# A change to a kernel

A Trainium2 kernel in raw Bass. Each change is traced through the code before it is run; then its result is given, and at the end why.

## The inputs

From the reference program:

~~~python
kernel_name = 'mk_early_fusion_d1_tok_img768_r4_190a8d'
~~~

The reference program's inputs, by name, type and shape:

~~~text
x: float32 [32, 3, 96, 96]
txt: float32 [32, 128, 192]
L0_tok_W: float32 [192, 768]
L0_tok_b: float32 [192]
L0_tok_cls_tok: float32 [1, 1, 192]
L0_tok_pos_emb: float32 [1, 37, 192]
L0_attn_W_qkv: float32 [192, 4608]
L0_attn_b_qkv: float32 [4608]
L0_attn_W_proj: float32 [1536, 192]
L0_attn_b_proj: float32 [192]
L0_ffn_gate_w: float32 [8, 192]
L0_ffn_w13: float32 [8, 1024, 192]
L0_ffn_w2: float32 [8, 192, 512]
L0_ffn_norm_w: float32 [8, 192]
~~~

## The kernel

This version passes the check below. Parts that the changes do not touch are left out, as marked.

~~~python
from contextlib import ExitStack
import concourse.bass as bass
from concourse import mybir
F32 = mybir.dt.float32
F32R = mybir.dt.float32r
I32 = mybir.dt.int32
ALU = mybir.AluOpType
ACT = mybir.ActivationFunctionType
AXIS = mybir.AxisListType
HEADS = 8
PATCH = 16
HIDDEN = 512
TOP_K = 2
TICKS = 64
CHUNKS = 4
TILES = 4
# ... lines 17 to 23 left out
        self.before, self.first, self.each = before, first, each
# ... lines 25 to 55 left out
def build(nc, x, txt, tok_w, tok_b, cls_tok, pos_emb, w_qkv, b_qkv, w_proj, b_proj, gate_w, w13, w2, norm_w, out):
    B, C, IMG, _ = x.shape
    TXT, D = txt.shape[1:]
    GRID = IMG // PATCH
    IMG_T = GRID * GRID + 1
    S = IMG_T + TXT
    N = B * S
    E = gate_w.shape[0]
    CAP = -(-5 * TOP_K * N // (4 * E))
    D0, D1 = split(D)
# ... lines 66 to 69 left out
    SP = S + 1
    ROWS = S * HEADS
    W = HEADS * D
    ROW = D + 1 + E + 1
    TM = -(-CAP // (CHUNKS * TILES))
    TM += TM % 2
    SLOTS = CHUNKS * TILES * TM
    CN = TILES * TM
    HT = HIDDEN // 128
    ADDED = 16 * TILES * CHUNKS // 2
    KP = C * PATCH * PATCH
    KT = KP // 128
    SEQS = min(B, 16)
    RT = B // SEQS
    IR = SEQS * GRID
# ... lines 85 to 88 left out
    images_rows = nc.dram_tensor("images_rows", (B, IMG_T, D), F32, kind="Internal").ap()
# ... lines 90 to 92 left out
    with persistent:
        def sb(name, shape, dt=F32, at=None):
            return (at or persistent).enter_context(nc.sbuf_tensor(name, shape, dt))
        def sem(name):
            return persistent.enter_context(nc.semaphore(name))
        bank = [persistent.enter_context(nc.psum_tensor(f"bank{n}", [128, 512], F32)) for n in range(8)]
        ring = bank[:GB]
        score_bank = bank[5:7]
        probs_t_bank = bank[7]
        ident = sb("ident", [128, 128])
        earlier = sb("earlier", [T0, T0])
        ones = sb("ones", [T0, T0])
        expert_no = sb("expert_no", [T0, 2, E])
        slot_base = sb("slot_base", [T0, 2, E])
        dump_row = sb("dump_row", [T0, 2, TOP_K])
        real = sb("real", [T0, 2, 1])
# ... lines 109 to 132 stand in the diff
        def sa(name, shape, dt=F32):
            return sb(name, shape, dt, attention)
        wq_h = sa("wq_h", [128, 3 * W], F32R)
        wq_l = sa("wq_l", [128, 3 * W], F32R)
        wq_hl = sa("wq_hl", [128, 3 * W], F32R)
        wq_hb = sa("wq_hb", [128, 3 * W], F32R)
        wp_h = sa("wp_h", [128, HEADS, D], F32R)
        wp_l = sa("wp_l", [128, HEADS, D], F32R)
        wp_hl = sa("wp_hl", [128, HEADS, D], F32R)
        proj_bias = sa("proj_bias", [T0, D])
        gate_t = sa("gate_t", [128, 2, E])
# ... lines 144 to 163 stand in the diff
        q_l1 = sa("q_l1", [64, ROWS + 1], F32R)
# ... lines 165 to 171 left out
        v_l = sa("v_l", [T0, HEADS, 2, D], F32R)
        v_out = sa("v_out", [T0, 4, 2 * D])
        probs = sa("probs", [T0, 3, 2, SP])
        pt2_h = sa("pt2_h", [T0, 2, 2, SP], F32R)
        pt2_l = sa("pt2_l", [T0, 2, 2, SP], F32R)
        xt_h = sa("xt_h", [128, 2, SP], F32R)
        xt_l = sa("xt_l", [128, SP], F32R)
        xt_l1 = sa("xt_l1", [128, SP], F32R)
        h_in = sa("h_in", [T0, 2, D])
        h_res = sa("h_res", [T0, 2, D])
        x_norm = sa("x_norm", [T0, 2, D + D1])
        h_mid = sa("h_mid", [T0, 2, D])
        z_row = sa("z_row", [T0, 2, ROW])
# ... lines 185 to 198 left out
        base = sa("base", [T0, E])
# ... lines 200 to 204 left out
        def se(name, shape, dt=F32):
            return sb(name, shape, dt, experts)
# ... lines 207 to 209 left out
        up_l = se("up_l", [128, 2 * HT, 128], F32R)
        down_h = se("down_h", [128, HT, D], F32R)
        down_l = se("down_l", [128, HT, D], F32R)
        zs_in = se("zs_in", [TM, CHUNKS, TILES, ROW])
        zs = se("zs", [TM, 2, TILES, D + D1])
        zst_h = se("zst_h", [128, 2, 2, CN], F32R)
        zst_l = se("zst_l", [128, 2, 2, CN], F32R)
        silu = se("silu", [128, HT, CN])
        act = se("act", [128, 2, HT, CN])
# ... lines 219 to 224 stand in the diff
        h_loaded = sem("h_loaded")
# ... lines 226 to 263 left out
        ew_full = sem("ew_full")
# ... lines 265 to 270 stand in the diff
        zt_full = sem("zt_full")
# ... lines 272 to 280 left out
        y_added = [sem(f"y_added{n}") for n in range(2)]
        block = persistent.enter_context(nc.Block())
        def load_tokens(eng, dst, b, signal):
            eng.dma_start(dst[0:IMG_T, 0, :], images_rows[b]).then_inc(signal, 16)
            eng.dma_start(dst[IMG_T:T0, 0, :], txt[b, 0:T0 - IMG_T, :]).then_inc(signal, 16)
            eng.dma_start(dst[0:T1, 1, :], txt[b, T0 - IMG_T:TXT, :]).then_inc(signal, 16)
# ... lines 287 to 304 left out
        def carried(eng, row, carrier):
            cell = 1
            def wait(signal, value):
                nonlocal cell
                eng.wait_ge(signal, value)
                if not isinstance(value, int):
                    at = TICKS * row + cell
                    carrier(tick[0:1, at:at + 1])
                    cell += 1
            return wait
        def step_counter(eng, signal, wait=None):
            class Steps:
# ... lines 317 to 319 left out
                def __call__(self, ins, carry=False):
                    self.n += 1
                    ins.then_inc(signal, 1)
                    (wait if wait and carry else eng.wait_ge)(signal, self.start + self.n)
            return Steps()
        @block.sync
        def _(sp):
            def load_w(dst, src, third, signal):
                if third == 2:
                    sp.dma_start(dst, src).then_inc(signal, 16)
                    return
                to = dst.rearrange("p (n c) -> p n c", c=2 * D)
                of = src.rearrange("p (n k d) -> p n k d", k=2, d=D)
# ... lines 333 to 338 stand in the diff
                sp.dma_start(gate_t[:, 0, :], gate_cols[0:128, :]).then_inc(const_loaded, 16)
                sp.dma_start(gate_t[0:D1, 1, :], gate_cols[128:D, :]).then_inc(const_loaded, 16)
                norm_c = norm_w.rearrange("e d -> d e")
# ... lines 342 to 390 stand in the diff
                return rows[t * T0:t * T0 + (T1 if t else T0), c * 2 * D:(c + 1) * 2 * D]
# ... lines 392 to 406 left out
            def turn(i, part):
# ... lines 408 to 423 left out
                if part != "last":
# ... lines 425 to 431 stand in the diff
            store_v(0, 0, "before", 1)
            double_q(0, "before")
            def load_expert(e):
                rows = w13[e].rearrange("(t p) d -> p t d", p=128)
                sp.dma_start(up_raw[:, :, 0:D], rows).then_inc(ew_loaded, 16)
                sp.dma_start(up_raw[:, :, D:], rows[:, :, 128:D]).then_inc(ew_loaded, 16)
                sp.dma_start(down_raw[:, 0, :], w2[e, 0:128, :]).then_inc(ew_loaded, 16)
                sp.dma_start(down_raw[0:D1, 1, :], w2[e, 128:D, :]).then_inc(ew_loaded, 16)
            def load_z(e, chunks):
                for c in chunks:
                    src = slot_rows[bass.ds(e * SLOTS + c * CN, CN), :].rearrange("(t p) d -> p t d", p=TM)
                    sp.dma_start(zs_in[:, c, :, :], src).then_inc(z_loaded[c], 16)
# ... lines 444 to 449 left out
            sp.wait_ge(rows_scattered, 64 * B)
# ... lines 451 to 453 left out
            def turn3(e):
                sp.wait_ge(ew_full, e * 6 + 6)
                load_expert(e + 1)
                for c in range(CHUNKS):
                    sp.wait_ge(y_ready, e * CHUNKS + (c + 1))
                    sp.wait_ge(tokens_read, e * CHUNKS + (c + 1))
                    load_z(e + 1, [c])
            turn3(0)
            with sp.Fori(1, E - 1) as e:
                turn3(e)
            for added in y_added:
                sp.wait_ge(added, ADDED * E)
        @block.gpsimd
        def _(pool):
            wait = carried(pool, 0, lambda to: nc.gpsimd.tensor_tensor(to, tick[0:1, 0:1], tick[0:1, 0:1], ALU.add))
            step = step_counter(pool, pool_step, wait)
            nc.gpsimd.memset(ident[:], 0.0).then_inc(const_made, 1)
# ... lines 471 to 477 stand in the diff
            nc.gpsimd.affine_select(out=earlier[:], in_=earlier[:], compare_op=ALU.is_gt, fill=0.0, base=0,
                                    pattern=[[1, T0]], channel_multiplier=-1).then_inc(const_ready, 1)
            nc.gpsimd.affine_select(out=real[:], in_=real[:], compare_op=ALU.is_gt, fill=0.0, base=S,
                                    pattern=[[-T0, 2], [0, 1]], channel_multiplier=-1).then_inc(const_ready, 1)
            nc.gpsimd.memset(ones[:], 1.0).then_inc(const_ready, 1)
            nc.gpsimd.memset(minus_half[:], -0.5).then_inc(const_ready, 1)
            nc.gpsimd.iota(expert_no[:], pattern=[[0, 2], [1, E]], base=-E, channel_multiplier=0,
                           allow_small_or_imprecise_dtypes=True).then_inc(const_ready, 1)
            nc.gpsimd.iota(slot_base[:], pattern=[[0, 2], [SLOTS, E]], base=0, channel_multiplier=0,
# ... lines 487 to 511 stand in the diff
                step(nc.gpsimd.tensor_tensor(y, v, minus_half[0:T0, 0:2], ALU.pow))
            def rs_polish(which):
                v, y, t, u = (rs[:, which, k, :] for k in range(4))
                step(nc.gpsimd.tensor_tensor(t, y, y, ALU.mult))
                step(nc.gpsimd.tensor_tensor(t, t, v, ALU.mult), carry=True)
                step(nc.gpsimd.tensor_scalar(u, t, -0.5, 1.5, ALU.mult, ALU.add))
                return nc.gpsimd.tensor_tensor(y, y, u, ALU.mult)
            def v_low(b, n):
                wait(v_high, b * HALF + (n + 1))
                g = slice(2 * n, 2 * n + 2)
                nc.gpsimd.tensor_tensor(v_l[:, g], v_l[:, g].bitcast(F32), v_h[:, g].bitcast(F32), ALU.subtract).then_inc(v_ready, 1)
            def ln1_start(b):
                wait(ln1_stats, b + 1)
                nc.gpsimd.tensor_scalar(neg_mean[:], mean_var[:, 0, :, 0], -1.0, 0.0, ALU.mult, ALU.add)
                rs_start(0)
            def ln1_apply(t):
                m, r = neg_mean[:, t:t + 1], rs[:, 0, 1, t:t + 1]
                nc.gpsimd.tensor_scalar(x_norm[:, t, 0:D], h_in[:, t, :], m, r, ALU.add, ALU.mult)
                nc.gpsimd.tensor_scalar(x_norm[:, t, D:], h_in[:, t, 128:D], m, r, ALU.add, ALU.mult).then_inc(x_ready, 1)
# ... lines 531 to 574 left out
            def turn(i, part, start):
# ... lines 576 to 592 left out
                wait(ln2_stats, i + 1)
# ... lines 594 to 597 left out
                        v_low(i + 1, n)
# ... lines 599 to 611 stand in the diff
            step(rs_polish(0))
            for t in range(2):
                ln1_apply(t)
            for n in range(2):
# ... lines 616 to 621 stand in the diff
            at = at + n0 + (LAST - 1) * n_mid
# ... lines 623 to 626 left out
            at += step.n
# ... lines 628 to 638 stand in the diff
                                        ALU.subtract).then_inc(act_low, 1)
            def add_rows(e, c, first):
                if c == 0 and not first:
                    for added in y_added:
                        wait(added, e * ADDED)
                wait(tokens_read, e * CHUNKS + (c + 1))
                wait(y_ready, e * CHUNKS + (c + 1))
                for t in range(TILES):
                    pool.indirect_dma_start(
                        out=out, out_offset=bass.IndirectOffsetOnAxis(ap=token_i[:, c, t:t + 1], axis=0),
# ... lines 649 to 655 stand in the diff
                        add_rows(e, c - 1, first)
                add_rows(e, CHUNKS - 1, first)
            turn3(0, True)
            with pool.Fori(1, E) as e:
                turn3(e, False)
# ... lines 661 to 686 stand in the diff
                a.wait_ge(ring_full, position(part, i, name))
                return ring_bank(part, name)
            def qk_high(i, part, kind, n):
# ... lines 690 to 696 left out
                nc.scalar.copy(r[0:64, 2 * n + 1, :], src[64:128, 2, 0:S]).then_inc(ring_act, 1)
            def xt_high(i, part, b):
                src = use(part, i, ("xt", 0))[:, 0:2 * S].rearrange("p (k s) -> p k s", k=2)
                nc.scalar.copy(xt_h[:, :, 0:S], src).then_inc(ring_act, 1)
# ... lines 701 to 724 left out
            def o_high(i, part, g):
                src = use(part, i, ("pv", g))
                cols = slice(S * g, S * (g + 1))
# ... lines 728 to 735 left out
            def turn(i, part):
# ... lines 737 to 761 left out
                    v_evac(i, part, i + 1, 4)
# ... lines 763 to 769 stand in the diff
            for kind in "qk":
# ... lines 771 to 778 left out
            def up_high(e, u):
                a.wait_ge(ew_full, e * 6 + (u + 1))
                nc.scalar.copy(up_w[:, 2 * u:2 * u + 2], bank[u][:].rearrange("p (r k d) -> p r k d", r=2, k=2)).then_inc(ew_high, 1)
            def down_high(e, u):
                a.wait_ge(ew_full, e * 6 + (u + 5))
                nc.scalar.copy(down_h[:, 2 * u:2 * u + 2, :], bank[4 + u][:, 0:2 * D].rearrange("p (h d) -> p h d", h=2)).then_inc(ew_high, 1)
# ... lines 785 to 837 left out
            with a.Fori(1, E - 1) as e:
                turn3(e, True)
            turn3(E - 1, False)
        @block.vector
        def _(v):
# ... lines 843 to 892 stand in the diff
                e = uses.who(name)
# ... lines 894 to 1017 left out
            def turn(i, part, start):
# ... lines 1019 to 1054 left out
                        qk_low(i, part, "k", n)
                route_logits(part, i, i)
# ... lines 1057 to 1063 stand in the diff
            step.turn(at)
            ln1_stat(0)
# ... lines 1066 to 1089 left out
            def down_low(e, u):
                v.wait_ge(ew_high, e * 6 + (u + 5))
                hs = slice(2 * u, 2 * u + 2)
                nc.vector.tensor_tensor(down_l[:, hs, :], bank[4 + u][:, 0:2 * D].rearrange("p (h d) -> p h d", h=2),
                                        down_h[:, hs, :].bitcast(F32), ALU.subtract).then_inc(ew_low, 1)
# ... lines 1095 to 1098 left out
            v.wait_ge(rows_scattered, 64 * B)
            nc.vector.memset(minus_half[0:1, 2:3], -0.5).then_inc(stage2_done, 1)
            v.wait_ge(stage2_done, 4)
            def z_scale(e, c):
                v.wait_ge(z_loaded[c], e * 16 + 16)
                if not (isinstance(e, int) and e == 0 and c < 2):
                    v.wait_ge(zt_full, e * CHUNKS + (c - 1))
                for t in range(TILES):
                    s_ = zs_in[:, c, t, ROW - 1:ROW]
# ... lines 1108 to 1113 stand in the diff
                    last = nc.vector.scalar_tensor_tensor(zst_l[:, c % 2, k, :], bank[4 + k][:, 0:CN],
                                                          norm_cols[:, k, bass.ds(e, 1)], zst_h[:, c % 2, k, :].bitcast(F32),
                                                          ALU.mult, ALU.subtract)
                last.then_inc(zt_low, 1)
            def gated(e, c, h):
# ... lines 1119 to 1121 left out
                nc.vector.tensor_tensor(act[:, c % 2, h, :], silu[:, h, :], bank[n % 4][:, 0:CN], ALU.mult).then_inc(act_ready, 1)
            def y_rows(e, c, first):
                v.wait_ge(z_weighted, e * CHUNKS + (c + 1))
                if not (first and c < 2):
                    v.wait_ge(y_added[c % 2], e * ADDED + 16 * TILES * (c // 2))
# ... lines 1127 to 1164 left out
            with v.Fori(1, E - 1) as e:
                turn3(e, False, True)
            turn3(E - 1, False, False)
        @block.tensor
        def _(pe):
            def passes(dst, pairs):
# ... lines 1171 to 1203 stand in the diff
            pe.wait_ge(const_loaded, 16 * 6)
# ... lines 1205 to 1227 left out
            def x_side(t=None):
                cols = slice(0, SP) if t is None else slice(t * T0, t * T0 + (T1 if t else T0))
# ... lines 1230 to 1237 left out
            def qk(i, part, kind, n):
                dst = use(part, i, (kind, n))
                first = (0 if kind == "q" else W) + 2 * n * D
                for k in range(3):
                    cols = slice(first + 128 * k, first + 128 * k + 128)
# ... lines 1243 to 1253 left out
            def v_product(i, part, n):
# ... lines 1255 to 1259 left out
                cols = slice(2 * W + c * 2 * D, 2 * W + (c + 1) * 2 * D)
# ... lines 1261 to 1418 left out
            def down(e, c, first):
# ... lines 1420 to 1424 left out
                for t in range(TILES):
                    rows = slice(t * TM, (t + 1) * TM)
                    pairs = []
# ... lines 1428 to 1461 left out
            turn3(0, True, True)
# ... lines 1463 to 1469 stand in the diff
    capacity = -(-5 * TOP_K * tokens // (4 * experts))
    tile = -(-capacity // (CHUNKS * TILES))
    return CHUNKS * TILES * (tile + tile % 2)
def kernel(**inputs):
# ... lines 1474 to 1485 left out
    rows = tokens + slots_of(tokens, arrays["in_L0_ffn_gate_w"].shape[0])
# ... lines 1487 to 1490 left out
~~~

## The check

Each version is built for the chip and then run in the instruction-level simulator with its race detector on. The run must end, and the outputs must be finite and agree with the reference within bounds. A version can fail by a data race, a semaphore race, a deadlock, NaN or inf, wrong values, a read of memory that it has not written, or a refusal by the build. The simulator fills memory that was never written with NaN and refuses most reads of bytes that still belong to an earlier tile.

## Change 1, to the kernel above

~~~diff
--- before.py
+++ after.py
@@ -109,24 +109,33 @@
         minus_half = sb("minus_half", [128, 4])
         tick = sb("tick", [1, 3 * TICKS])
         norm_cols = sb("norm_cols", [128, 2, E])
+        tile_first = sb("tile_first", [TM, CHUNKS, TILES])
+        empty_row = sb("empty_row", [TM, ROW])
         const_made = sem("const_made")
         const_ready = sem("const_ready")
         const_loaded = sem("const_loaded")
         slots_cleared = sem("slots_cleared")
-        w_loaded = sem("w_loaded")
+        w_loaded = [sem(f"w_loaded{n}") for n in range(4)]
         w_high = sem("w_high")
         w_low = sem("w_low")
+        w_rows_cleared = sem("w_rows_cleared")
         bias_loaded = sem("bias_loaded")
         bias_high = sem("bias_high")
+        bias_low = sem("bias_low")
+        bias_placed = sem("bias_placed")
+        tok_loaded = sem("tok_loaded")
         images_loaded = sem("images_loaded")
         image_args_loaded = sem("image_args_loaded")
         regrouped = sem("regrouped")
         token_bias = sem("token_bias")
+        tok_full = sem("tok_full")
+        tok_high = sem("tok_high")
+        tok_low = sem("tok_low")
         pt_full = sem("pt_full")
         pt_high = sem("pt_high")
         pt_low = sem("pt_low")
         emb_full = sem("emb_full")
-        emb_free = sem("emb_free")
+        emb_ready = sem("emb_ready")
         emb_stored = sem("emb_stored")
         stage1_done = sem("stage1_done")
         attention = ExitStack()
@@ -144,20 +153,22 @@
         stage1 = ExitStack()
         def s1(name, shape, dt=F32):
             return sb(name, shape, dt, stage1)
-        w_raw = s1("w_raw", [128, 2, W])
+        w_raw = [s1(f"w_raw{n}", [128, 2, W]) for n in range(2)]
         img = s1("img", [IR, C, PY])
         img_grouped = s1("img_grouped", [IR, GRID, KP])
         tok_raw = s1("tok_raw", [128, 2, KP])
         tok_h = s1("tok_h", [128, KT, D], F32R)
         tok_l = s1("tok_l", [128, KT, D], F32R)
-        pt_h = s1("pt_h", [128, KT, IR], F32R)
-        pt_l = s1("pt_l", [128, KT, IR], F32R)
+        pt_h = s1("pt_h", [128, 2, KT, IR], F32R)
+        pt_l = s1("pt_l", [128, 2, KT, IR], F32R)
         pos = s1("pos", [IR, GRID * D])
         tok_bias = s1("tok_bias", [IR, D])
         emb = s1("emb", [IR, GRID, D])
         cls = s1("cls", [B, D])
         cls_pos = s1("cls_pos", [B, D])
-        init_row = s1("init_row", [TM, CHUNKS * TILES, ROW])
+        bias_raw = s1("bias_raw", [W // 128, 2 * D])
+        bias_h = s1("bias_h", [W // 128, 2 * D], F32R)
+        bias_l = s1("bias_l", [W // 128, 2 * D], F32R)
         stage1.close()
         q_h = sa("q_h", [128, 2, ROWS + 1], F32R)
         q_l = sa("q_l", [128, ROWS + 1], F32R)
@@ -219,6 +230,7 @@
         act_h = se("act_h", [128, 2, HT, CN], F32R)
         act_l = se("act_l", [128, 2, HT, CN], F32R)
         y_out = se("y_out", [TM, 2, TILES, D])
+        token_f = se("token_f", [TM, TILES])
         token_i = se("token_i", [TM, CHUNKS, TILES], I32)
         experts.close()
         pads_ready = sem("pads_ready")
@@ -265,6 +277,7 @@
         ew_high = sem("ew_high")
         ew_low = sem("ew_low")
         z_loaded = [sem(f"z_loaded{n}") for n in range(CHUNKS)]
+        empty_marked = sem("empty_marked")
         tokens_read = sem("tokens_read")
         z_scaled = sem("z_scaled")
         z_weighted = sem("z_weighted")
@@ -333,6 +346,55 @@
                 for k in range(2):
                     sp.dma_start(to[:, :, 128 * k:128 * k + 128], of[:, :, k, 0:128]).then_inc(signal, 16)
                     sp.dma_start(to[:, :, 256 + D1 * k:256 + D1 * k + D1], of[:, :, k, 128:D]).then_inc(signal, 16)
+            sp.dma_start(tok_raw[:, 0, :], tok_w[0:128, :]).then_inc(tok_loaded, 16)
+            sp.dma_start(tok_raw[0:D1, 1, :], tok_w[128:D, :]).then_inc(tok_loaded, 16)
+            def load_images(r):
+                src = x[r * SEQS:(r + 1) * SEQS].rearrange("b c (g y) w -> b g c (y w)", y=PATCH)
+                for s in range(SEQS):
+                    sp.dma_start(img[s * GRID:(s + 1) * GRID, :, :], src[s]).then_inc(images_loaded, 16)
+            def load_third(n):
+                raw = w_raw[n % 2]
+                cols = slice(n * W, (n + 1) * W)
+                load_w(raw[:, 0, :], w_qkv[0:128, cols], n, w_loaded[n])
+                for half in range(2):
+                    load_w(raw[half * D1:(half + 1) * D1, 1, :], w_qkv[128:D, cols], n, w_loaded[n])
+            def store_images(r):
+                sp.wait_ge(emb_ready, GRID * (r + 1))
+                for s in range(SEQS):
+                    dst = images_rows[r * SEQS + s, 1:IMG_T, :].rearrange("(h w) d -> h w d", w=GRID)
+                    sp.dma_start(dst, emb[s * GRID:(s + 1) * GRID, :, :]).then_inc(emb_stored, 16)
+            load_images(0)
+            load_third(0)
+            sp.dma_start(tok_bias[:], tok_b.rearrange("(a d) -> a d", a=1).to_broadcast([IR, D])).then_inc(image_args_loaded, 16)
+            pos_rows = pos_emb[0, 1:IMG_T, :].rearrange("(h w) d -> h (w d)", w=GRID)
+            for s in range(SEQS):
+                sp.dma_start(pos[s * GRID:(s + 1) * GRID, :], pos_rows).then_inc(image_args_loaded, 16)
+            sp.dma_start(cls[:], cls_tok[0].to_broadcast([B, D])).then_inc(image_args_loaded, 16)
+            sp.dma_start(cls_pos[:], pos_emb[0, 0:1, :].to_broadcast([B, D])).then_inc(image_args_loaded, 16)
+            load_third(1)
+            for r in range(1, RT):
+                sp.wait_ge(regrouped, GRID * r)
+                load_images(r)
+            for n in range(3):
+                rows = W // (2 * D)
+                load_w(bias_raw[n * rows:(n + 1) * rows, :], b_qkv[n * W:(n + 1) * W].rearrange("(n c) -> n c", c=2 * D), n, bias_loaded)
+            sp.wait_ge(w_low, 1)
+            load_third(2)
+            sp.wait_ge(token_bias, 2)
+            sp.dma_start(images_rows[:, 0, :], cls[:]).then_inc(emb_stored, 16)
+            for r in range(RT - 1):
+                store_images(r)
+            sp.wait_ge(w_low, 2)
+            wp = w_proj.rearrange("(h d) n -> d h n", d=D)
+            as_heads = w_raw[1][:].rearrange("p a (h n) -> p a h n", h=HEADS)
+            sp.dma_start(as_heads[:, 0], wp[0:128]).then_inc(w_loaded[3], 16)
+            for half in range(2):
+                sp.dma_start(as_heads[half * D1:(half + 1) * D1, 1], wp[128:D]).then_inc(w_loaded[3], 16)
+            sp.wait_ge(w_rows_cleared, 1)
+            sp.wait_ge(bias_high, 1)
+            sp.dma_start(wq_hb[64:65, :].bitcast(F32), bias_h[:].bitcast(F32)).then_inc(bias_placed, 16)
+            sp.wait_ge(bias_low, 1)
+            sp.dma_start(wq_hb[96:97, :].bitcast(F32), bias_l[:].bitcast(F32)).then_inc(bias_placed, 16)
             sp.dma_start(proj_bias[:], b_proj.rearrange("(a d) -> a d", a=1).to_broadcast([T0, D])).then_inc(const_loaded, 16)
             with nc.allow_non_contiguous_dma(reason="few small columns"):
                 gate_cols = gate_w.rearrange("e d -> d e")
@@ -342,49 +404,9 @@
                 sp.dma_start(norm_cols[:, 0, :], norm_c[0:128, :]).then_inc(const_loaded, 16)
                 sp.dma_start(norm_cols[0:D1, 1, :], norm_c[128:D, :]).then_inc(const_loaded, 16)
                 sp.dma_start(norm_cols[D1:2 * D1, 1, :], norm_c[128:D, :]).then_inc(const_loaded, 16)
-            sp.dma_start(tok_raw[:, 0, :], tok_w[0:128, :]).then_inc(image_args_loaded, 16)
-            sp.dma_start(tok_raw[0:D1, 1, :], tok_w[128:D, :]).then_inc(image_args_loaded, 16)
-            sp.dma_start(tok_bias[:], tok_b.rearrange("(a d) -> a d", a=1).to_broadcast([IR, D])).then_inc(image_args_loaded, 16)
-            pos_rows = pos_emb[0, 1:IMG_T, :].rearrange("(h w) d -> h (w d)", w=GRID)
-            for s in range(SEQS):
-                sp.dma_start(pos[s * GRID:(s + 1) * GRID, :], pos_rows).then_inc(image_args_loaded, 16)
-            sp.dma_start(cls[:], cls_tok[0].to_broadcast([B, D])).then_inc(image_args_loaded, 16)
-            sp.dma_start(cls_pos[:], pos_emb[0, 0:1, :].to_broadcast([B, D])).then_inc(image_args_loaded, 16)
-            for r in range(RT):
-                if r:
-                    sp.wait_ge(regrouped, r)
-                for s in range(SEQS):
-                    src = x[r * SEQS + s].rearrange("c (g y) w -> g c (y w)", y=PATCH)
-                    sp.dma_start(img[s * GRID:(s + 1) * GRID, :, :], src).then_inc(images_loaded, 16)
-            for n in range(3):
-                if n:
-                    sp.wait_ge(w_low, n)
-                cols = slice(n * W, (n + 1) * W)
-                load_w(w_raw[:, 0, :], w_qkv[0:128, cols], n, w_loaded)
-                for half in range(2):
-                    load_w(w_raw[half * D1:(half + 1) * D1, 1, :], w_qkv[128:D, cols], n, w_loaded)
-            sp.wait_ge(w_low, 3)
-            wp = w_proj.rearrange("(h d) n -> d h n", d=D)
-            as_heads = w_raw[:].rearrange("p a (h n) -> p a h n", h=HEADS)
-            sp.dma_start(as_heads[:, 0], wp[0:128]).then_inc(w_loaded, 16)
-            for half in range(2):
-                sp.dma_start(as_heads[half * D1:(half + 1) * D1, 1], wp[128:D]).then_inc(w_loaded, 16)
-            sp.wait_ge(w_low, 4)
-            for row in (64, 96):
-                for n in range(2):
-                    load_w(w_raw[row:row + 1, n, :], b_qkv[n * W:(n + 1) * W].rearrange("(a d) -> a d", a=1), n, bias_loaded)
-            sp.wait_ge(bias_high, 2)
-            for row in (64, 96):
-                sp.dma_start(w_raw[row:row + 1, 0, :], b_qkv[2 * W:3 * W].rearrange("(a d) -> a d", a=1)).then_inc(bias_loaded, 16)
-            for r in range(RT):
-                sp.wait_ge(emb_free, GRID * (r + 1))
-                for s in range(SEQS):
-                    dst = images_rows[r * SEQS + s, 1:IMG_T, :].rearrange("(h w) d -> h w d", w=GRID)
-                    sp.dma_start(dst, emb[s * GRID:(s + 1) * GRID, :, :]).then_inc(emb_stored, 16)
-            sp.wait_ge(token_bias, 2)
-            sp.dma_start(images_rows[:, 0, :], cls[:]).then_inc(emb_stored, 16)
+            store_images(RT - 1)
             sp.wait_ge(emb_stored, 16 * (B + 1))
-            sp.wait_ge(slots_cleared, 16 * (E + 1))
+            sp.wait_ge(bias_placed, 32)
             def v_chunk(n):
                 t, c = n // 4, n % 4
                 rows = v_rows.rearrange("(s h) d -> s (h d)", h=HEADS)
@@ -425,7 +447,7 @@
                     double_q(i, part)
                     store_v(i + 1, i, part, 1)
             sp.wait_ge(stage1_done, 4)
-            sp.wait_ge(pads_ready, 1)
+            sp.wait_ge(pads_ready, 2)
             load_tokens(sp, h_in, 0, h_loaded)
             store_v(0, 0, "before", 0)
             load_v(0, 0)
@@ -471,7 +493,7 @@
             nc.gpsimd.memset(earlier[:], 1.0).then_inc(const_made, 1)
             nc.gpsimd.memset(real[:], 1.0).then_inc(const_made, 1)
             nc.gpsimd.memset(tick[:], 0.0).then_inc(const_made, 1)
-            nc.gpsimd.memset(init_row[:], 0.0).then_inc(const_made, 1)
+            nc.gpsimd.memset(empty_row[:], 0.0).then_inc(const_made, 1)
             pool.wait_ge(const_made, 5)
             nc.gpsimd.affine_select(out=ident[:], in_=ident[:], compare_op=ALU.not_equal, fill=1.0, base=0,
                                     pattern=[[-1, 128]], channel_multiplier=1).then_inc(const_ready, 1)
@@ -487,25 +509,20 @@
                            allow_small_or_imprecise_dtypes=True).then_inc(const_ready, 1)
             nc.gpsimd.iota(dump_row[:], pattern=[[2 * T0, 2], [T0, TOP_K]], base=E * SLOTS, channel_multiplier=1,
                            allow_small_or_imprecise_dtypes=True).then_inc(const_ready, 1)
-            nc.gpsimd.iota(init_row[:, :, D:D + 1], pattern=[[TM, CHUNKS * TILES], [0, 1]], base=N, channel_multiplier=1,
+            nc.gpsimd.iota(tile_first[:], pattern=[[TILES * TM, CHUNKS], [TM, TILES]], base=0, channel_multiplier=0,
                            allow_small_or_imprecise_dtypes=True).then_inc(const_ready, 1)
-            pool.wait_ge(const_ready, 9)
+            nc.gpsimd.iota(empty_row[:, D:D + 1], pattern=[[0, 1]], base=N, channel_multiplier=1,
+                           allow_small_or_imprecise_dtypes=True).then_inc(const_ready, 1)
+            pool.wait_ge(const_ready, 10)
+            pool.wait_ge(emb_stored, 16 * (B + 1))
+            pool.wait_ge(bias_placed, 32)
+            pool.engine_nop().then_inc(stage1_done, 1)
+            pool.wait_ge(stage1_done, 4)
             for e in range(E):
                 dst = slot_rows[e * SLOTS:(e + 1) * SLOTS, :].rearrange("(t p) d -> p t d", p=TM)
-                pool.dma_start(dst, init_row[:]).then_inc(slots_cleared, 16)
-            pool.dma_start(out[N:N + SLOTS, :].rearrange("(t p) d -> p t d", p=TM), init_row[:, :, 0:D]).then_inc(slots_cleared, 16)
-            for r in range(RT):
-                pool.wait_ge(images_loaded, 16 * SEQS * (r + 1))
-                if r:
-                    pool.wait_ge(pt_full, KT + 2 * GRID * r)
-                for gw in range(GRID):
-                    src = img[:].rearrange("p c (y g x) -> p (c y) g x", g=GRID, x=PATCH)[:, :, gw, :]
-                    last = nc.gpsimd.tensor_copy(img_grouped[:, gw, :].rearrange("p (r x) -> p r x", x=PATCH), src)
-                last.then_inc(regrouped, 1)
-            pool.wait_ge(emb_stored, 16 * (B + 1))
-            pool.wait_ge(slots_cleared, 16 * (E + 1))
-            pool.engine_nop().then_inc(stage1_done, 1)
-            pool.wait_ge(stage1_done, 4)
+                pool.dma_start(dst, empty_row[:].unsqueeze(1).to_broadcast([TM, CHUNKS * TILES, ROW])).then_inc(slots_cleared, 16)
+            pool.dma_start(out[N:N + SLOTS, :].rearrange("(t p) d -> p t d", p=TM),
+                           empty_row[:, 0:D].unsqueeze(1).to_broadcast([TM, CHUNKS * TILES, D])).then_inc(slots_cleared, 16)
             def rs_start(which):
                 v, y, t, u = (rs[:, which, k, :] for k in range(4))
                 step(nc.gpsimd.tensor_scalar(v, mean_var[:, which, :, 1], LN_EPS, None, ALU.add))
@@ -599,13 +616,13 @@
                 rms_scale(i)
                 return step.n
             pads = [q_h[:, :, ROWS:], q_l[:, ROWS:], q_l1[:, ROWS:], k_h[:, ROWS:], k_l[:, ROWS:], k_hl[:, ROWS:],
-                    v_l[:], probs[:], xt_h[:], xt_l[:], xt_l1[0:64, :], h_in[:], h_res[:], base[:], z_row[:]]
+                    xt_h[:], xt_l[:], xt_l1[0:64, :], h_in[:], h_res[:], base[:], z_row[:]]
             for p in pads:
                 step(nc.gpsimd.memset(p.bitcast(F32) if p.dtype == F32R else p, 0.0))
             step(nc.gpsimd.memset(xt_l1[64:128, :].bitcast(F32), 1.0))
             nc.gpsimd.iota(z_row[:, :, D:D + 1], pattern=[[T0, 2], [0, 1]], base=-S, channel_multiplier=1,
                            allow_small_or_imprecise_dtypes=True).then_inc(pads_ready, 1)
-            wait(pads_ready, 1)
+            wait(pads_ready, 2)
             at = step.n
             step.turn(at)
             ln1_start(0)
@@ -616,6 +633,7 @@
                 v_low(0, n)
             at += step.n
             n0 = turn(0, "first", at)
+            pool.wait_ge(slots_cleared, 16 * (E + 1))
             n_mid = n0 + 11
             with pool.Fori(1, LAST) as i:
                 assert turn(i, "mid", (i - 1) * n_mid + (at + n0)) == n_mid, step.n - n0
@@ -628,11 +646,6 @@
             wait(rows_scattered, 64 * B)
             pool.engine_nop().then_inc(stage2_done, 1)
             wait(stage2_done, 4)
-            def token_numbers(e, c, first):
-                wait(z_loaded[c], e * 16 + 16)
-                if not first:
-                    wait(y_added[c % 2], e * ADDED - (64 if c < 2 else 0))
-                nc.gpsimd.tensor_copy(token_i[:, c, :], zs_in[:, c, :, D]).then_inc(tokens_read, 1)
             def act_lows(e, c, h):
                 pool.wait_ge(act_high, e * CHUNKS * HT + (c * HT + h + 1))
                 nc.gpsimd.tensor_tensor(act_l[:, c % 2, h, :], act[:, c % 2, h, :], act_h[:, c % 2, h, :].bitcast(F32),
@@ -649,7 +662,6 @@
                         in_=y_out[:, c % 2, t, :], in_offset=None, compute_op=ALU.add).then_inc(y_added[c % 2], 16)
             def turn3(e, first):
                 for c in range(CHUNKS):
-                    token_numbers(e, c, first)
                     for h in range(HT):
                         act_lows(e, c, h)
                     if c:
@@ -661,26 +673,42 @@
         @block.scalar
         def _(a):
             wait = carried(a, 1, lambda to: nc.scalar.copy(to, tick[0:1, 0:1]))
-            for n in range(3):
-                a.wait_ge(w_loaded, 16 * (12, 24, 27)[n])
+            def regroup(r, gw):
+                src = img[:].rearrange("p c (y g x) -> p (c y) g x", g=GRID, x=PATCH)[:, :, gw, :]
+                nc.scalar.copy(img_grouped[:, gw, :].rearrange("p (r x) -> p r x", x=PATCH), src).then_inc(regrouped, 1)
+            def third_high(n):
+                a.wait_ge(w_loaded[n], 16 * (12, 12, 3)[n])
                 cols = slice(n * W, (n + 1) * W)
-                nc.scalar.copy(wq_h[:, cols], w_raw[:, 0, :]).then_inc(w_high, 1)
-                nc.scalar.copy(wq_hl[:, cols], w_raw[:, 1, :]).then_inc(w_high, 1)
-            a.wait_ge(w_loaded, 16 * 30)
-            as_heads = w_raw[:].rearrange("p a (h n) -> p a h n", h=HEADS)
-            nc.scalar.copy(wp_h[:], as_heads[:, 0]).then_inc(w_high, 1)
-            nc.scalar.copy(wp_hl[:], as_heads[:, 1]).then_inc(w_high, 1)
-            for k in range(KT):
-                a.wait_ge(pt_full, k + 1)
-                nc.scalar.copy(tok_h[:, k, :], bank[k % 2][:, 0:D]).then_inc(pt_high, 1)
-            for g in range(RT * GRID):
+                nc.scalar.copy(wq_h[:, cols], w_raw[n % 2][:, 0, :])
+                nc.scalar.copy(wq_hb[0:D1, cols], w_raw[n % 2][0:D1, 1, :])
+                nc.scalar.copy(wq_hl[:, cols], w_raw[n % 2][:, 1, :]).then_inc(w_high, 1)
+            def patches_high(g):
                 for half in range(2):
                     n = 2 * g + half
-                    a.wait_ge(pt_full, KT + n + 1)
-                    src = bank[2 + n % 2][:, 0:3 * IR].rearrange("p (k r) -> p k r", k=3)
-                    nc.scalar.copy(pt_h[:, 3 * half:3 * half + 3, :], src).then_inc(pt_high, 1)
+                    a.wait_ge(pt_full, n + 1)
+                    src = bank[n % 4][:, 0:3 * IR].rearrange("p (k r) -> p k r", k=3)
+                    nc.scalar.copy(pt_h[:, g % 2, 3 * half:3 * half + 3, :], src).then_inc(pt_high, 1)
+            a.wait_ge(images_loaded, 16 * SEQS)
+            for gw in range(GRID):
+                regroup(0, gw)
+            for k in range(KT):
+                a.wait_ge(tok_full, k + 1)
+                nc.scalar.copy(tok_h[:, k, :], bank[4 + k % 2][:, 0:D]).then_inc(tok_high, 1)
+            for r in range(RT):
+                third_high(r)
+                for gw in range(GRID):
+                    patches_high(r * GRID + gw)
+                if r == 0:
+                    a.wait_ge(bias_loaded, 16 * 9)
+                    nc.scalar.copy(bias_h[:], bias_raw[:]).then_inc(bias_high, 1)
+            for n in range(RT, 3):
+                third_high(n)
+            a.wait_ge(w_loaded[3], 16 * 3)
+            as_heads = w_raw[1][:].rearrange("p a (h n) -> p a h n", h=HEADS)
+            nc.scalar.copy(wp_h[:], as_heads[:, 0])
+            nc.scalar.copy(wp_hl[:], as_heads[:, 1]).then_inc(w_high, 1)
             a.wait_ge(emb_stored, 16 * (B + 1))
-            a.wait_ge(bias_high, 3)
+            a.wait_ge(bias_placed, 32)
             nc.scalar.copy(minus_half[0:1, 3:4], minus_half[0:1, 3:4]).then_inc(stage1_done, 1)
             a.wait_ge(stage1_done, 4)
             def use(part, i, name):
@@ -763,7 +791,7 @@
                 route_exps(i)
                 for n in range(5, 8) if nxt else []:
                     v_evac(i, part, i + 1, n)
-            a.wait_ge(pads_ready, 1)
+            a.wait_ge(pads_ready, 2)
             xt_high(0, "before", 0)
             for n in range(8):
                 v_evac(0, "before", 0, n)
@@ -843,50 +871,63 @@
             wait = carried(v, 2, lambda to: nc.vector.tensor_copy(to, tick[0:1, 0:1]))
             step = step_counter(v, dve_step)
             alone = [step_counter(v, signal, wait) for signal in stats_step]
-            for n in range(3):
-                v.wait_ge(w_high, 2 * (n + 1))
+            def regroup(r, gw):
+                v.wait_ge(pt_full, 2 * ((r - 1) * GRID + gw + 1))
+                src = img[:].rearrange("p c (y g x) -> p (c y) g x", g=GRID, x=PATCH)[:, :, gw, :]
+                nc.vector.tensor_copy(img_grouped[:, gw, :].rearrange("p (r x) -> p r x", x=PATCH), src).then_inc(regrouped, 1)
+            def third_low(n):
+                v.wait_ge(w_high, n + 1)
                 cols = slice(n * W, (n + 1) * W)
-                nc.vector.tensor_copy(wq_hb[0:D1, cols], wq_hl[0:D1, cols].bitcast(F32))
-                nc.vector.memset(wq_hb[64:128, cols].bitcast(F32), 0.0)
-                nc.vector.tensor_tensor(wq_l[:, cols], w_raw[:, 0, :], wq_h[:, cols].bitcast(F32), ALU.subtract)
-                step(nc.vector.tensor_tensor(wq_hl[64:128, cols], w_raw[64:128, 1, :],
-                                             wq_hl[64:128, cols].bitcast(F32), ALU.subtract))
-                nc.vector.memset(tok_l[:, 0, 0:1].bitcast(F32), 0.0).then_inc(w_low, 1)
-            v.wait_ge(w_high, 8)
-            as_heads = w_raw[:].rearrange("p a (h n) -> p a h n", h=HEADS)
-            nc.vector.tensor_tensor(wp_l[:], as_heads[:, 0], wp_h[:].bitcast(F32), ALU.subtract)
-            step(nc.vector.tensor_tensor(wp_hl[64:128], as_heads[64:128, 1], wp_hl[64:128].bitcast(F32), ALU.subtract))
-            nc.vector.memset(tok_l[:, 0, 0:1].bitcast(F32), 0.0).then_inc(w_low, 1)
-            for n in range(3):
-                v.wait_ge(bias_loaded, 16 * (16 if n < 2 else 18))
-                cols = slice(n * W, (n + 1) * W)
-                src = w_raw[:, n % 2, :]
-                nc.vector.tensor_copy(wq_hb[64:65, cols], src[64:65, :])
-                step(nc.vector.tensor_copy(wq_hb[96:97, cols], src[96:97, :]))
-                nc.vector.tensor_tensor(wq_hb[96:97, cols], src[96:97, :], wq_hb[96:97, cols].bitcast(F32),
-                                        ALU.subtract).then_inc(bias_high, 1)
-            v.wait_ge(bias_high, 3)
-            v.wait_ge(image_args_loaded, 16 * (5 + SEQS))
+                raw = w_raw[n % 2]
+                nc.vector.tensor_tensor(wq_l[:, cols], raw[:, 0, :], wq_h[:, cols].bitcast(F32), ALU.subtract)
+                nc.vector.tensor_tensor(wq_hl[64:128, cols], raw[64:128, 1, :], wq_hl[64:128, cols].bitcast(F32),
+                                        ALU.subtract).then_inc(w_low, 1)
+            def patches_low(g):
+                for half in range(2):
+                    n = 2 * g + half
+                    v.wait_ge(pt_high, n + 1)
+                    src = bank[n % 4][:, 0:3 * IR].rearrange("p (k r) -> p k r", k=3)
+                    ks = slice(3 * half, 3 * half + 3)
+                    nc.vector.tensor_tensor(pt_l[:, g % 2, ks, :], src, pt_h[:, g % 2, ks, :].bitcast(F32), ALU.subtract).then_inc(pt_low, 1)
+            def embedded(g):
+                r, gw = g // GRID, g % GRID
+                if gw == 0 and r:
+                    v.wait_ge(emb_stored, 16 * (SEQS * r + 1))
+                v.wait_ge(emb_full, g + 1)
+                nc.vector.tensor_tensor(emb[:, gw, :], bank[6 + g % 2][0:IR, 0:D], pos_g[:, gw, :], ALU.add).then_inc(emb_ready, 1)
+            nc.vector.memset(wq_hb[64:128, :].bitcast(F32), 0.0).then_inc(w_rows_cleared, 1)
+            for k in range(KT):
+                v.wait_ge(tok_high, k + 1)
+                nc.vector.tensor_tensor(tok_l[:, k, :], bank[4 + k % 2][:, 0:D], tok_h[:, k, :].bitcast(F32), ALU.subtract).then_inc(tok_low, 1)
+            v.wait_ge(image_args_loaded, 16 * (3 + SEQS))
             pos_g = pos[:].rearrange("p (w d) -> p w d", w=GRID)
             nc.vector.tensor_tensor(pos_g, pos_g, tok_bias[:].unsqueeze(1).to_broadcast([IR, GRID, D]), ALU.add).then_inc(token_bias, 1)
             nc.vector.tensor_tensor(cls[:], cls[:], cls_pos[:], ALU.add).then_inc(token_bias, 1)
-            for k in range(KT):
-                v.wait_ge(pt_high, k + 1)
-                nc.vector.tensor_tensor(tok_l[:, k, :], bank[k % 2][:, 0:D], tok_h[:, k, :].bitcast(F32), ALU.subtract).then_inc(pt_low, 1)
             v.wait_ge(token_bias, 2)
-            for g in range(RT * GRID):
-                r, gw = g // GRID, g % GRID
-                for half in range(2):
-                    n = 2 * g + half
-                    v.wait_ge(pt_high, KT + n + 1)
-                    src = bank[2 + n % 2][:, 0:3 * IR].rearrange("p (k r) -> p k r", k=3)
-                    ks = slice(3 * half, 3 * half + 3)
-                    nc.vector.tensor_tensor(pt_l[:, ks, :], src, pt_h[:, ks, :].bitcast(F32), ALU.subtract).then_inc(pt_low, 1)
-                if gw == 0 and r:
-                    v.wait_ge(emb_stored, 16 * SEQS * r)
-                v.wait_ge(emb_full, g + 1)
-                nc.vector.tensor_tensor(emb[:, gw, :], bank[4][0:IR, 0:D], pos_g[:, gw, :], ALU.add).then_inc(emb_free, 1)
+            for r in range(RT):
+                third_low(r)
+                for gw in range(GRID):
+                    g = r * GRID + gw
+                    patches_low(g)
+                    if gw:
+                        embedded(g - 1)
+                if r + 1 < RT:
+                    v.wait_ge(images_loaded, 16 * SEQS * (r + 2))
+                    for gw in range(GRID):
+                        regroup(r + 1, gw)
+                embedded(r * GRID + GRID - 1)
+                if r == 0:
+                    v.wait_ge(bias_high, 1)
+                    nc.vector.tensor_tensor(bias_l[:], bias_raw[:], bias_h[:].bitcast(F32), ALU.subtract).then_inc(bias_low, 1)
+            for n in range(RT, 3):
+                third_low(n)
+            v.wait_ge(w_high, 4)
+            as_heads = w_raw[1][:].rearrange("p a (h n) -> p a h n", h=HEADS)
+            nc.vector.tensor_tensor(wp_l[:], as_heads[:, 0], wp_h[:].bitcast(F32), ALU.subtract)
+            nc.vector.tensor_tensor(wp_hl[64:128], as_heads[64:128, 1], wp_hl[64:128].bitcast(F32), ALU.subtract).then_inc(w_low, 1)
+            v.wait_ge(w_low, 4)
             v.wait_ge(emb_stored, 16 * (B + 1))
+            v.wait_ge(bias_placed, 32)
             nc.vector.memset(minus_half[0:1, 2:3], -0.5).then_inc(stage1_done, 1)
             v.wait_ge(stage1_done, 4)
             def use(part, i, name):
@@ -1057,7 +1098,9 @@
                 choose_likelihood(i)
                 choose_expert(0)
                 return step.n
-            v.wait_ge(pads_ready, 1)
+            step(nc.vector.memset(probs[:], 0.0))
+            nc.vector.memset(v_l[:].bitcast(F32), 0.0).then_inc(pads_ready, 1)
+            v.wait_ge(pads_ready, 2)
             nc.vector.memset(logits[:], 0.0)
             step(nc.vector.memset(h_mid[:], 0.0))
             at = step.n
@@ -1108,6 +1151,12 @@
                     nc.vector.tensor_scalar(zs[:, c % 2, t, 0:D], zs_in[:, c, t, 0:D], s_, None, ALU.mult)
                     last = nc.vector.tensor_scalar(zs[:, c % 2, t, D:], zs_in[:, c, t, 128:D], s_, None, ALU.mult)
                 last.then_inc(z_scaled, 1)
+                if not (isinstance(e, int) and e == 0):
+                    v.wait_ge(y_added[c % 2], e * ADDED - (64 if c < 2 else 0))
+                number = zs_in[:, c, :, D]
+                nc.vector.scalar_tensor_tensor(token_f[:], number, float(N), tile_first[:, c, :], ALU.is_ge, ALU.mult).then_inc(empty_marked, 1)
+                v.wait_ge(empty_marked, e * CHUNKS + (c + 1))
+                nc.vector.tensor_tensor(token_i[:, c, :], token_f[:], number, ALU.add).then_inc(tokens_read, 1)
             def zt_l(e, c):
                 v.wait_ge(zt_high, e * CHUNKS + (c + 1))
                 for k in range(2):
@@ -1171,33 +1220,42 @@
                 for n, (lhs, rhs) in enumerate(pairs):
                     last = nc.tensor.matmul(dst, lhs, rhs, start=(n == 0), stop=(n == len(pairs) - 1))
                 return last
-            pe.wait_ge(const_ready, 9)
-            pe.wait_ge(image_args_loaded, 16 * (5 + SEQS))
+            def turn_patches(g):
+                r, gw = g // GRID, g % GRID
+                pe.wait_ge(regrouped, g + 1)
+                for half in range(2):
+                    n = 2 * g + half
+                    if n >= 4:
+                        pe.wait_ge(pt_low, n - 3)
+                    for k in range(3):
+                        kk = 3 * half + k
+                        last = nc.tensor.transpose(bank[n % 4][:, k * IR:(k + 1) * IR],
+                                                   img_grouped[:, gw, 128 * kk:128 * kk + 128], ident[0:IR, 0:IR])
+                    last.then_inc(pt_full, 1)
+            def embed(g):
+                if g >= 2:
+                    pe.wait_ge(emb_ready, g - 1)
+                pe.wait_ge(pt_low, 2 * g + 2)
+                pairs = []
+                for k in range(KT):
+                    ph, pl = pt_h[:, g % 2, k, :], pt_l[:, g % 2, k, :]
+                    pairs += [(ph, tok_h[:, k, :]), (ph, tok_l[:, k, :]), (pl, tok_h[:, k, :])]
+                passes(bank[6 + g % 2][0:IR, 0:D], pairs).then_inc(emb_full, 1)
+            pe.wait_ge(const_ready, 10)
+            pe.wait_ge(tok_loaded, 32)
             for k in range(KT):
                 if k >= 2:
-                    pe.wait_ge(pt_low, k - 1)
-                nc.tensor.transpose(bank[k % 2][:, 0:128], tok_raw[:, 0, 128 * k:128 * k + 128], ident[:])
-                nc.tensor.transpose(bank[k % 2][:, 128:D], tok_raw[0:D1, 1, 128 * k:128 * k + 128], ident[0:D1, 0:D1]).then_inc(pt_full, 1)
+                    pe.wait_ge(tok_low, k - 1)
+                nc.tensor.transpose(bank[4 + k % 2][:, 0:128], tok_raw[:, 0, 128 * k:128 * k + 128], ident[:])
+                nc.tensor.transpose(bank[4 + k % 2][:, 128:D], tok_raw[0:D1, 1, 128 * k:128 * k + 128], ident[0:D1, 0:D1]).then_inc(tok_full, 1)
+            turn_patches(0)
+            pe.wait_ge(tok_low, KT)
             for g in range(RT * GRID):
-                r, gw = g // GRID, g % GRID
-                if gw == 0:
-                    pe.wait_ge(regrouped, r + 1)
-                for half in range(2):
-                    n = 2 * g + half
-                    if n >= 2:
-                        pe.wait_ge(pt_low, KT + n - 1)
-                    for k in range(3):
-                        kk = 3 * half + k
-                        last = nc.tensor.transpose(bank[2 + n % 2][:, k * IR:(k + 1) * IR],
-                                                   img_grouped[:, gw, 128 * kk:128 * kk + 128], ident[0:IR, 0:IR])
-                    last.then_inc(pt_full, 1)
-                if g:
-                    pe.wait_ge(emb_free, g)
-                pe.wait_ge(pt_low, KT + 2 * g + 2)
-                pairs = []
-                for k in range(KT):
-                    pairs += [(pt_h[:, k, :], tok_h[:, k, :]), (pt_h[:, k, :], tok_l[:, k, :]), (pt_l[:, k, :], tok_h[:, k, :])]
-                passes(bank[4][0:IR, 0:D], pairs).then_inc(emb_full, 1)
+                if g + 1 < RT * GRID and (g + 1) % GRID:
+                    turn_patches(g + 1)
+                embed(g)
+                if g + 1 < RT * GRID and (g + 1) % GRID == 0:
+                    turn_patches(g + 1)
             pe.wait_ge(emb_stored, 16 * (B + 1))
             nc.tensor.transpose(bank[0][0:1, 0:1], ident[0:1, 0:1], ident[0:1, 0:1]).then_inc(stage1_done, 1)
             pe.wait_ge(stage1_done, 4)
@@ -1463,7 +1521,6 @@
             with pe.Fori(1, E - 1) as e:
                 turn3(e, False, True)
             turn3(E - 1, False, False)
-    return SLOTS
 _INS = ["x", "txt", "L0_tok_W", "L0_tok_b", "L0_tok_cls_tok", "L0_tok_pos_emb", "L0_attn_W_qkv", "L0_attn_b_qkv",
         "L0_attn_W_proj", "L0_attn_b_proj", "L0_ffn_gate_w", "L0_ffn_w13", "L0_ffn_w2", "L0_ffn_norm_w"]
 def slots_of(tokens, experts):
~~~

### Trace

1. The diff, in order.
- Declarations: `tile_first`, `empty_row`; `w_loaded` becomes four semaphores; new `w_rows_cleared`, `bias_low`, `bias_placed`, `tok_*`, `emb_ready`, `empty_marked`; `w_raw` doubled, `pt_h`/`pt_l` doubled, `bias_raw/h/l` added, `init_row` removed, `token_f` added.
- Sync queue: stage 1 loads reordered, bias rows placed by DMA into `wq_hb[64:65]` and `[96:97]`; the wait on `slots_cleared` removed; `pads_ready` 2.
- Pool: slot clearing moved after `stage1_done`, from a broadcast `empty_row`; regrouping removed; `v_l`, `probs` pads moved to Vector; `slots_cleared` wait after turn "first"; `token_numbers` removed.
- Scalar: regroup for r=0, weights, patches, bias high.
- Vector: weight lows, patches, embeddings, regroup for r≥1, pads, token numbers.
- Tensor: tok transposes in banks 4-5, patches in banks 0-3, embeddings in banks 6-7.
- `return SLOTS` removed.

2. Sizes. KP=768, so C=3, KT=6. `w_loaded` thresholds (12, 12, 3): `load_w` gives 4 DMAs for thirds 0 and 1, called 3 times, 12; third 2 gives 3. They match. The name "img768_r4" and D=192 (D1=64 fits `wq_hb[0:D1]` beside rows 64:128) are consistent. RT may be 2, with B=32 or so; the text is for general RT.

3. Does the sync queue deadlock? It loads tok, images 0, third 0, args, third 1. For r≥1 it waits `regrouped` ≥ GRID*r. Scalar regroups r=0 after `images_loaded` 16*SEQS: GRID increments. That closes for r=1. For r=2, GRID*2 needs Vector's `regroup(1)`, which comes after `third_low(0)`, `patches_low` and `embedded`; these need third 0 and `token_bias`, all loaded. But before it `embedded(GRID)` at r=1 needs `emb_stored`, only for later groups; `regroup(2)` follows `embedded(2*GRID-2)`, which waits `emb_stored`, whose store lies after the load loop. With RT≥3 that would hang. Scalar's `for n in range(RT, 3)` and `third_high(r)` for r in range(RT) index `(12,12,3)[n]`, so RT≤3, and third 3 is separate.

4. Is RT 3? SEQS=min(B,16), RT=B//SEQS. IR=SEQS*GRID must be ≤128, so GRID≤8. `load_third(2)` waits `w_low` 1 and goes to `w_raw[0]`; Scalar at r=2 would need it. B=48 is unusual; B is a power of two in all likelihood, so RT is 1 or 2. The printed inputs give x as [32, 3, 96, 96], so B is 32 and RT is 2.

5. RT=2 in order. Sync: images 1 after `regrouped` GRID; then 3 bias loads: thirds 0 and 1 give 4 DMAs each, third 2 gives 1, total 9, matching `16 * 9`. Wait `w_low` 1: Vector after `w_high` 1. Then `token_bias` 2, cls store, `store_images(0)` waits `emb_ready` GRID: Vector's last `embedded(GRID-1)` comes after `regroup(1)`, which needs images 1, loaded before. Vector then waits `bias_high`; Scalar copies bias after `patches_high` of r=0. Closed. Vector r=1: `third_low(1)`, `patches_low(GRID)`, then `embedded(GRID)` waits `emb_stored` 16*(SEQS+1): cls plus 16 stores, matched exactly. No cycle. Sync `w_low` 2, then the projection; `w_low` 4 is reached by Vector after thirds and projection.

6. Is `w_raw[0]` overwritten while read? Third 2 is written after `w_low`≥1. Scalar's three copies of third 0 precede `w_high` 1, and Vector's instructions wait on that. Only the last of each group increments. Vector's first `tensor_tensor(wq_l, raw[:,0])` has no increment; `w_low` comes from the next one on the same in-order engine. Does completion of the later prove completion of the earlier? The Trainium skill calls ScalarE and VectorE queues strict FIFO, and says updates fire on instruction completion. The earlier code left `wq_l` writes the same way behind a `memset`. The same holds for Scalar. The write and later increment are in-order; closed.

7. `wq_hb` rows 0:D1 are written by Scalar, 64:128 by Vector memset, then `w_rows_cleared`. Sync waits that, then writes rows 64 and 96 with F32 DMA: `wq_hb[64:65, :]` is [1, 3W], `bias_h[:]` is [W//128, 2D]. W=8D=1536, W//128=12, 2D=384, product 4608=3W. Shapes [1,4608] and [12,384] differ, equal in elements. Rows per third: W//(2D)=4, 3*4=12, matching. Does the DMA builder accept differing shapes with equal counts? No printed line states the rule. The order is right: partition n holds chunk n, so the flat walk gives columns n*384 onward. The regrouped layout in `load_w` (k0 128, k1 128, then D1 tails) is applied per row of 384: `dst` [4,384] rearranged `"p (n c) -> p n c"` gives n=1, whereas `src` after `rearrange("(n c) -> n c")` is [4,384], and `"p (n k d) -> p n k d"` gives n=1. Same permutation as in weights. Third 2 is plain. Fine.

8. Who orders `bias_l` and `bias_placed` for its readers? Tensor waits `emb_stored` 16*(B+1) and then `stage1_done` 4, which needs Pool, Scalar, Vector, each behind `bias_placed` 32; fine. Weight writes by Scalar and Vector are before their increments.

9. PSUM. Patches: n uses bank n%4, Tensor waits `pt_low` n-3 for n≥4: `pt_low`≥n-3 means n-4 is done. Good. tok: banks 4,5, `tok_low` k-1 closes k-2. Embedding banks 6,7: `embed(g)` waits `emb_ready` g-1, so g-2 is read. `turn_patches(g+1)` is issued before `embed(g)`: needs `pt_low` up to 2g+3-3=2g, Vector's `patches_low(g-1)`. Vector does `patches_low(g)` then `embedded(g-1)`. No cycle: `embedded(g-1)` needs `embed(g-1)`, issued before `turn_patches(g+1)`.

10. `pt_h[:, g%2]` is overwritten by group g after embed(g-2) read it? Scalar waits only `pt_full` n+1 for g; Tensor issued `turn_patches(g)` before `embed(g-1)` but after `embed(g-2)`, and MATMULs complete in program order, so `pt_full` for g implies embed(g-2) is done. `pt_l` follows through `pt_high`. Closed.

11. `img` and `img_grouped`. Scalar's regroup reads `img`; images 1 wait `regrouped` GRID. Vector's `regroup(1, gw)` waits `pt_full` 2*(gw+1), so the old `img_grouped[gw]` was consumed. It reads images after `images_loaded` 16*SEQS*2; all first. Tensor's `regrouped` g+1 for r=1 is Vector's GRID+gw+1. Scalar's increments precede. At g=GRID-1 `turn_patches(GRID)` is after `embed(GRID-1)`; Vector has `regroup(1)` before `embedded(GRID-1)`; closed.

12. `emb` overwritten: Vector at r=1 waits the store. `pos_g` is updated in place before `token_bias` 2, waited. Args count: tok_bias 1, pos SEQS, cls 2 = 3+SEQS. Good. Vector's closure `pos_g` is defined before use.

13. Stage 1 end. `stage1_done` 4: Pool, Scalar, Vector, Tensor; Pool's nop waits `emb_stored` and `bias_placed`. Tensor's first attention use of const loads waits `const_loaded` 16*6; the semaphore still gets proj_bias, gate 2, norm 3. Sync itself waits `stage1_done` 4 before attention loads. `stage1.close()` memory is reused by v_l, probs, q_h; the pads are after `stage1_done`. `empty_row` and `tile_first` are persistent, so Pool's DMAs there are safe.

14. Slot clearing versus scatter. `slot_rows` clears are waited by Pool after turn "first", before the loop. Does turn "first" scatter rows? The lines of `turn` on Pool are left out; the scatter of sequence i could be in the turn of i+1, and `const_ready` naming says nothing. The author's placement before "mid" fits that. The count 16*(E+1) matches E+1 DMAs. Out dump rows are needed only in stage 3, ordered behind `rows_scattered` on Pool.

15. Token numbers. `empty_row` holds N+p for partition p; `tile_first` [c,t] = c*TILES*TM + t*TM. Sum N+p+(c*4+t)*TM equals the old iota. Real rows have number < N, mask 0. `number` [TM,TILES], `tile_first[:, c, :]` [TM,TILES]: shapes match. `token_f` reuse: the next `empty_marked` write follows the prior `tokens_read` instruction on the same Vector queue; WAR in order. `z_scaled` waits include z loading.

16. Hazards on `token_i`: Vector waits `y_added[c%2]` ≥ e*ADDED-64 for c<2, ADDED=16*4*2=128. For c=0 at e: `y_added[0]` ≥128e-64 says chunk 0 of e-1 is done. For c≥2, 128e. Does Vector deadlock? Pool adds chunk c-1 within turn3, last chunk 3 of e-1 after `y_ready`, by Vector's `y_rows`. If `z_scale(e+1, c)` sits inside the previous turn before `y_rows(e, 2/3)`, then c=0 needs adds of e chunk 0 only, and c=1 chunk 1. The previous `token_numbers(e, c≥2)` on Pool waited the same values; on Vector, `z_scale(e, 2)` waits chunk 2 of e-1, with `zt_full` waits suggesting two chunks ahead, so chunks 0 and 1 of e+1 at most precede the previous turn's end. Vector wait e*128 in `y_rows` exists already. The turn3 body is left out.

17. Shared semaphore values: `y_added` -64 with only one chunk per 64 in flight? Adds for chunk 0 and 2 of e-1 on one semaphore: value 64 might be met by mixed completions of chunks 0 and 2. `y_rows(e-1,2)` waits `y_added` ≥64 before writing y_out, and the adds of chunk 2 wait `y_ready`, so chunk 2 adds begin only after 64. Closed.

18. Sync's `turn3` reloads `zs_in` chunk c after `tokens_read` and `y_ready`. The `z_scale` reads precede `tokens_read` on Vector. Pool's `act_lows` unchanged.

19. Pads: `pads_ready` 2, incremented by Pool's iota and Vector's memset. Vector's `probs` memset goes through `step`, a `step_counter` on `dve_step`; `at = step.n` follows and counts it. Scalar, Sync, Pool and Vector wait 2. Tensor's reads of `v_l` follow Scalar's copies of it. `v_l` has T0 rows; first written by Vector's memset, and by Pool after the pads wait.

20. Weighing. Stage-1 handshakes all close for RT of 1 or 2; the risk left is the DMA with unequal shapes, the broadcast source and the scatter position in Pool's unprinted turn. The riskiest new access is the scatter over cleared `slot_rows`, closed by `pool.wait_ge(slots_cleared, 16 * (E + 1))`, provided no scatter precedes it. A pass is forecast.

Verdict before the run: it passes the check (chance of passing: 70 in 100).

### Result

The version failed with a data race.

~~~text
RaceCondition: Single-core race (core 0)
WRITE(token_f) without proper synchronization with prior op READ(token_f) which is DVE instruction #3794, but this WRITE is only synchronized with DVE instructions through #3793.
Prior Instruction I-3317 : DVE TensorTensor wait:S[empty_marked]>=1 out=[dt.int32@token_i_set:[[16, 104], [1, 4]]] in=[dt.float32@token_f_set:[[4, 104], [1, 4]], dt.float32@zs_in_set+192:[[3232, 104], [202, 4]]] op=AluOpType.add  update:S[tokens_read]++1
Current Instruction I-3327 : DVE TensorScalarPtr out=[dt.float32@token_f_set:[[4, 104], [1, 4]]] in=[dt.float32@zs_in_set+1000:[[3232, 104], [202, 4]], 5280, dt.float32@tile_first_set+4:[[16, 104], [1, 4]]] op0=AluOpType.is_ge reverse0=False op1=AluOpType.mult reverse1=False apply_transpose=False is_tensor_scalar_addr=False is_scalar_tensor_tensor=True is_tensor_tensor_scan=False negate_second_output=False  update:S[empty_marked]++1
~~~

## Trying a fix

The message names two Vector instructions. The prior one, I-3317, is the add that reads token_f into token_i and increments tokens_read; it is DVE instruction #3794. The current one, I-3327, is the scalar_tensor_tensor that writes token_f again, for chunk 1 by its tile_first offset of 4. It is synchronized only through #3793. In z_scale, the wait on empty_marked covers the write before the read, but nothing waits on tokens_read before the next chunk writes the single [TM, TILES] buffer. Change 1 set this off with its token_f write; step 15 took queue order as enough. With the single buffer kept, a repair has to put the previous add's completion ahead of each new write. Waiting on tokens_read covers chunks and experts alike; a buffer per chunk would still be reused by the next expert.

~~~diff
--- before.py
+++ after.py
@@ -1154,4 +1154,6 @@
                 if not (isinstance(e, int) and e == 0):
                     v.wait_ge(y_added[c % 2], e * ADDED - (64 if c < 2 else 0))
+                if not (isinstance(e, int) and e == 0 and c == 0):
+                    v.wait_ge(tokens_read, e * CHUNKS + c)
                 number = zs_in[:, c, :, D]
                 nc.vector.scalar_tensor_tensor(token_f[:], number, float(N), tile_first[:, c, :], ALU.is_ge, ALU.mult).then_inc(empty_marked, 1)
~~~

Before chunk c of expert e, exactly e * CHUNKS + c additions have incremented tokens_read, all earlier on the Vector queue, so the wait can be met and covers the last read of token_f. No buffer grows. The remaining risk is a fault that this one hid: the moved y_added waits inside the left-out Vector turn3 could race or deadlock, or values could differ. A pass is more likely than not. Chance of passing: 82 in 100.

The patched version passed the check.

The run confirms that ordering Vector's `tokens_read` increment before the next `token_f` write cures the race; the patched version was not run on a chip. It keeps one small buffer and gives up letting that write follow the read unwaited. Slices of `token_f` per chunk are another place to mend. That such a buffer "would still be reused by the next expert" is no objection: `z_loaded[c]` follows Sync's `tokens_read` wait and so orders that reuse. The patch's count of "exactly e * CHUNKS + c additions" rests on Vector's left-out `turn3` calling `z_scale` once per chunk and in chunk order.

## Why change 1 failed

The rule that decides the case comes from the message: Vector queue order alone does not order a write after an earlier read. Before the change Pool's `token_numbers` copied `zs_in[:, c, :, D]` straight into the chunk's own slice of `token_i`, so no scratch tile was shared between chunks.

A chip is probably unharmed. The Trainium skill's PSUM page gives a strict FIFO for the VectorE queue, and the eight scaling `tensor_scalar` operations of chunk 1 stand before its write. The measured warning on its VectorE page is about read-after-write, the opposite order.

The trace in hindsight. Step 15 reached the exact pair and closed it wrongly: "the next `empty_marked` write follows the prior `tokens_read` instruction on the same Vector queue; WAR in order". The printed code showed one `token_f` for all chunks, and for e = 0 the `y_added` wait is skipped too. Step 20 therefore left this pair out when it listed "the risk left".

Step 6 differs. There a later increment on the same engine is waited on and covers the earlier instructions, which the message's "through #3793" supports.

Step 3 is also false that RT = 3 would hang for the reason it gives. The load for r = 2 needs 2 * GRID, and `regroup(1)` supplies that during r = 0, before `embedded(GRID)` waits for a store. Step 14's suspicion, a scatter ahead of slot clearing, was only a reservation, and the patched version keeps that order and passes.

To carry over. When a scratch tile is written, then read, in every round on one Vector queue, look for a wait that covers the last read before the next write; the wait between write and read does not cover it.
